# Context-chunk loads moved from the sync engine's queue to the scalar engine's queue in the K/V projection phase

A Trainium2 kernel in raw Bass, reviewed for correctness before it was run.

## The reference

~~~python
import numpy as np
import jax
import jax.numpy as jnp
def _softmax(x, axis=-1):
    return jax.nn.softmax(x, axis=axis)
def _gelu(x):
    return jax.nn.gelu(x, approximate=True)
def _silu(x):
    return jax.nn.silu(x)
def _sigmoid(x):
    return jax.nn.sigmoid(x)
def _layernorm(x, axis=-1, eps=1e-05):
    m = jnp.mean(x, axis=axis, keepdims=True)
    v = jnp.var(x, axis=axis, keepdims=True)
    return (x - m) / jnp.sqrt(v + eps)
def _scatter_add(tgt, idx, src, axis=0):
    return tgt.at[idx].add(src)
def _segment_sum(src, seg, n):
    return jax.ops.segment_sum(src, seg, n)
kernel_name = 'mk_xattn_seq_d1_seqx_r8_61e8bb'
def setup_inputs(seed: int=0):
    np.random.seed(seed)
    _w = jnp.asarray
    def _rec_inputs():
        import jax
        import jax.numpy as jnp
        _rk = jax.random.key(seed)
        x = 7.22e-05 + 1 * jax.random.normal(jax.random.fold_in(_rk, 1), (8, 256, 256), jnp.float32)
        _lenS = 256 - jax.random.randint(jax.random.fold_in(_rk, 7), (8,), 0, max(1, 256 // 4) + 1, jnp.int32)
        _lenS2 = 1601 - jax.random.randint(jax.random.fold_in(_rk, 8), (8,), 0, max(1, 1601 // 4) + 1, jnp.int32)
        _ctx_2048P = jax.random.normal(jax.random.fold_in(_rk, 11), (8, 16, 256), jnp.float32)
        _ctx_2048c = jax.random.dirichlet(jax.random.fold_in(_rk, 511), 0.3 * jnp.ones((16,), jnp.float32), (8, 1601))
        _ctx_2048t = jnp.einsum('bsk,bkd->bsd', _ctx_2048c, _ctx_2048P)
        _ctx_2048t = _ctx_2048t * jax.lax.rsqrt(jnp.mean(jnp.square(_ctx_2048t)) + 1e-12) * 0.953939
        ctx_2048 = 2.81802e-05 + 1.00001 * (_ctx_2048t + 0.3 * jax.random.normal(jax.random.fold_in(_rk, 611), (8, 1601, 256), jnp.float32))
        _validS = jnp.arange(256)[None, :] < _lenS[:, None]
        _validS2 = jnp.arange(1601)[None, :] < _lenS2[:, None]
        _causal = jnp.tril(jnp.ones((256, 256), dtype=bool))
        mask_BxS2_bf1 = jnp.ones((8, 1601), dtype=bool)
        return (x, ctx_2048, mask_BxS2_bf1)
    x, ctx_2048, mask_BxS2_bf1 = _rec_inputs()
    def _L0_xattn_setup():
        import jax, jax.numpy as jnp
        import numpy as np
        D = 256
        H = 16
        HD = D // H
        INNER = 4 * D
        EPS = 1e-05
        def layer_norm(x, w, b):
            mu = jnp.mean(x, axis=-1, keepdims=True)
            var = jnp.mean(jnp.square(x - mu), axis=-1, keepdims=True)
            return (x - mu) * jax.lax.rsqrt(var + EPS) * w + b
        key = jax.random.key(seed)
        ks = jax.random.split(key, 12)
        B, LQ, LK = (4, 128, 256)
        std = 0.02
        inp = {'hidden_states': jax.random.normal(ks[0], (B, LQ, D), jnp.float32), 'encoder_hidden_states': jax.random.normal(ks[1], (B, LK, D), jnp.float32), 'encoder_attention_mask': jnp.ones((B, LK), dtype=bool), 'ln1_w': jnp.ones((D,), jnp.float32), 'ln1_b': jnp.zeros((D,), jnp.float32), 'q_w': jax.random.normal(ks[2], (D, D), jnp.float32) * std, 'q_b': jnp.zeros((D,), jnp.float32), 'k_w': jax.random.normal(ks[3], (D, D), jnp.float32) * std, 'k_b': jnp.zeros((D,), jnp.float32), 'v_w': jax.random.normal(ks[4], (D, D), jnp.float32) * std, 'v_b': jnp.zeros((D,), jnp.float32), 'cproj_w': jax.random.normal(ks[5], (D, D), jnp.float32) * std, 'cproj_b': jnp.zeros((D,), jnp.float32), 'ln2_w': jnp.ones((D,), jnp.float32), 'ln2_b': jnp.zeros((D,), jnp.float32), 'fc_w': jax.random.normal(ks[6], (D, INNER), jnp.float32) * std, 'fc_b': jnp.zeros((INNER,), jnp.float32), 'proj_w': jax.random.normal(ks[7], (INNER, D), jnp.float32) * std, 'proj_b': jnp.zeros((D,), jnp.float32)}
        return inp
    _L0_xattn_all = _L0_xattn_setup()
    _L0_xattn_in = {k: v for k, v in _L0_xattn_all.items() if k in ('ln1_w', 'ln1_b', 'q_w', 'q_b', 'k_w', 'k_b', 'v_w', 'v_b', 'cproj_w', 'cproj_b', 'ln2_w', 'ln2_b', 'fc_w', 'fc_b', 'proj_w', 'proj_b')}
    del _L0_xattn_all
    return {'x': x, 'ctx_2048': ctx_2048, 'mask_BxS2_bf1': mask_BxS2_bf1, 'L0_xattn_ln1_w': _L0_xattn_in['ln1_w'], 'L0_xattn_ln1_b': _L0_xattn_in['ln1_b'], 'L0_xattn_q_w': _L0_xattn_in['q_w'], 'L0_xattn_q_b': _L0_xattn_in['q_b'], 'L0_xattn_k_w': _L0_xattn_in['k_w'], 'L0_xattn_k_b': _L0_xattn_in['k_b'], 'L0_xattn_v_w': _L0_xattn_in['v_w'], 'L0_xattn_v_b': _L0_xattn_in['v_b'], 'L0_xattn_cproj_w': _L0_xattn_in['cproj_w'], 'L0_xattn_cproj_b': _L0_xattn_in['cproj_b'], 'L0_xattn_ln2_w': _L0_xattn_in['ln2_w'], 'L0_xattn_ln2_b': _L0_xattn_in['ln2_b'], 'L0_xattn_fc_w': _L0_xattn_in['fc_w'], 'L0_xattn_fc_b': _L0_xattn_in['fc_b'], 'L0_xattn_proj_w': _L0_xattn_in['proj_w'], 'L0_xattn_proj_b': _L0_xattn_in['proj_b']}
def reference(x, ctx_2048, mask_BxS2_bf1, L0_xattn_ln1_w, L0_xattn_ln1_b, L0_xattn_q_w, L0_xattn_q_b, L0_xattn_k_w, L0_xattn_k_b, L0_xattn_v_w, L0_xattn_v_b, L0_xattn_cproj_w, L0_xattn_cproj_b, L0_xattn_ln2_w, L0_xattn_ln2_b, L0_xattn_fc_w, L0_xattn_fc_b, L0_xattn_proj_w, L0_xattn_proj_b):
    import jax
    import jax.numpy as jnp
    def _L0_xattn_ref(hidden_states, encoder_hidden_states, encoder_attention_mask, ln1_w, ln1_b, q_w, q_b, k_w, k_b, v_w, v_b, cproj_w, cproj_b, ln2_w, ln2_b, fc_w, fc_b, proj_w, proj_b):
        import jax, jax.numpy as jnp
        import numpy as np
        D = 256
        H = 16
        HD = D // H
        INNER = 4 * D
        EPS = 1e-05
        def layer_norm(x, w, b):
            mu = jnp.mean(x, axis=-1, keepdims=True)
            var = jnp.mean(jnp.square(x - mu), axis=-1, keepdims=True)
            return (x - mu) * jax.lax.rsqrt(var + EPS) * w + b
        B, LQ, _ = hidden_states.shape
        LK = encoder_hidden_states.shape[1]
        residual = hidden_states
        x = layer_norm(hidden_states, ln1_w, ln1_b)
        q = (x @ q_w + q_b).reshape(B, LQ, H, HD).transpose(0, 2, 1, 3)
        k = (encoder_hidden_states @ k_w + k_b).reshape(B, LK, H, HD).transpose(0, 2, 1, 3)
        v = (encoder_hidden_states @ v_w + v_b).reshape(B, LK, H, HD).transpose(0, 2, 1, 3)
        scale = 1.0 / np.sqrt(HD).astype(np.float32)
        scores = jnp.einsum('bhqd,bhkd->bhqk', q, k) * scale
        mask = encoder_attention_mask[:, None, None, :]
        mask_value = jnp.finfo(scores.dtype).min
        scores = jnp.where(mask, scores, mask_value)
        attn = jax.nn.softmax(scores, axis=-1)
        out = jnp.einsum('bhqk,bhkd->bhqd', attn, v)
        out = out.transpose(0, 2, 1, 3).reshape(B, LQ, D)
        out = out @ cproj_w + cproj_b
        hidden = out + residual
        residual = hidden
        y = layer_norm(hidden, ln2_w, ln2_b)
        y = jax.nn.gelu(y @ fc_w + fc_b, approximate=True)
        y = y @ proj_w + proj_b
        return residual + y
    x = _L0_xattn_ref(x, ctx_2048, mask_BxS2_bf1, L0_xattn_ln1_w, L0_xattn_ln1_b, L0_xattn_q_w, L0_xattn_q_b, L0_xattn_k_w, L0_xattn_k_b, L0_xattn_v_w, L0_xattn_v_b, L0_xattn_cproj_w, L0_xattn_cproj_b, L0_xattn_ln2_w, L0_xattn_ln2_b, L0_xattn_fc_w, L0_xattn_fc_b, L0_xattn_proj_w, L0_xattn_proj_b)
    return x
_drawn_inputs = setup_inputs
def setup_inputs(seed=0):
    import zlib
    import numpy as np
    out = dict(_drawn_inputs(seed))
    spreads = {'L0_xattn_ln1_w': (1.0, 0.6),
     'L0_xattn_ln1_b': (0.0, 0.8),
     'L0_xattn_q_b': (0.0, 0.8),
     'L0_xattn_k_b': (0.0, 0.8),
     'L0_xattn_v_b': (0.0, 0.1),
     'L0_xattn_cproj_b': (0.0, 0.1),
     'L0_xattn_ln2_w': (1.0, 0.6),
     'L0_xattn_ln2_b': (0.0, 0.735),
     'L0_xattn_fc_b': (0.0, 0.1),
     'L0_xattn_proj_b': (0.0, 0.1)}
    factors = {'L0_xattn_q_w': 8.0, 'L0_xattn_k_w': 8.0}
    for name, (base, spread) in spreads.items():
        noise = np.random.default_rng([zlib.crc32(name.encode()), seed]).standard_normal(out[name].shape)
        drawn = base * np.exp(spread * noise) if base else spread * noise
        out[name] = jnp.asarray(drawn.astype(out[name].dtype))
    for name, factor in factors.items():
        out[name] = (out[name] * factor).astype(out[name].dtype)
    return out
~~~

## The kernel before

This version passed the check below.

Parts that the change does not touch are left out, as marked.

~~~python
from contextlib import ExitStack
import numpy as np
import concourse.bass as bass
from concourse import mybir
F32 = mybir.dt.float32
F32R = mybir.dt.float32r
BF16 = mybir.dt.bfloat16
U8 = mybir.dt.uint8
I32 = mybir.dt.int32
ALU = mybir.AluOpType
ACT = mybir.ActivationFunctionType
AX = mybir.AxisListType
P = 128
B, LQ, LK, D = 8, 256, 1601, 256
H, HD = 16, 16
INNER = 4 * D
KC = D // P
TOK = B * LQ // P
QT = LQ // P
KT = -(-LK // P)
KP = KT * P
TAIL = LK - (KT - 1) * P
HG = 4
SLOTS = H // HG
HM = P // HD
VW = HD + 1
NT = [3, 3, 3, 4]
CH = len(NT)
T0 = [sum(NT[:c]) for c in range(CH)]
NK = [min(LK, (T0[c] + NT[c]) * P) - T0[c] * P for c in range(CH)]
NKE = [n + n % 2 for n in NK]
NKM = max(NKE)
QSTACK = ((0, 3), (3, 2), (5, 1))
ROWS = 6 * HD
MASKROW, MAXROW = ROWS, ROWS + 1
KROWS = ROWS + 4
SCALE = 1.0 / float(np.sqrt(HD))
EPS = 1e-5
MASKED = 1e30
LARGE = 1e30
TG = 512
NTG = B * LQ // TG
TT = TG // P
NI = INNER // P
QG = HG * LQ
PBUF = 4
LAG = 2
MAXSTEPS = [1, 3, 5, 7]
OPENSTEPS = [5, 6, 7, 9]
class Section:
    pass
BLOCKKEYS = [[(q * 256, q, 0, 256) for q in range(QT)]]
ALLKEYS = [[(0, q, k, min(401, LK - k))] for q in range(QT) for k in range(0, LK, 401)]
def build(nc, x, ctx_t, mask, w_kv, w_qc, fc, pj, cols, rows, ident, out):
    stack = ExitStack()
    with stack:
        def sb(name, shape, dt, where=stack):
            return where.enter_context(nc.sbuf_tensor(name, shape, dt))
        def sem(name):
            return stack.enter_context(nc.semaphore(name))
        k_scr = nc.dram_tensor("k_scr", [B, 2, 3, P, KP], BF16).ap()
        v_scr = nc.dram_tensor("v_scr", [B, SLOTS, P, KT * HG * VW], F32).ap()
        q_scr = nc.dram_tensor("q_scr", [B, 2, 3, P, LQ], BF16).ap()
        mask_scr = nc.dram_tensor("mask_scr", [B, LK], BF16).ap()
        some_scr = nc.dram_tensor("some_scr", [1, B], F32).ap()
        S = stack.enter_context(nc.psum_tensor("S", [P, 4, 512], F32))
        O = stack.enter_context(nc.psum_tensor("O", [P, 2, 512], F32))
        MB = stack.enter_context(nc.psum_tensor("MB", [P, 512], F32))
        XB = stack.enter_context(nc.psum_tensor("XB", [P, 512], F32))
# ... lines 70 to 96 left out
        w_lo = sb("w_lo", [P, 2, KC, D], F32R, early)
        cT = sb("cT", [P, 2, KC, NKM], F32, early)
        c_hi = sb("c_hi", [P, CH, KC, NKM], F32R, early)
        c_lo = sb("c_lo", [P, CH, KC, NKM], F32R, early)
# ... lines 101 to 142 left out
        cols_in, rows_in, wkv_in, wqc_in, idn_in, x_in, xrest_in, mask_in = map(
            sem, ("cols_in", "rows_in", "wkv_in", "wqc_in", "idn_in", "x_in", "xrest_in", "mask_in"))
        ctx_in = [sem(f"ctx_in{c}") for c in range(CH)]
        k_out = [sem(f"k_out{i}") for i in range(2)]
        v_out = [sem(f"v_out{i}") for i in range(2)]
# ... lines 148 to 151 left out
        pads_set, w_split, mask_steps = map(sem, ("pads_set", "w_split", "mask_steps"))
        hi_done, lo_done = sem("hi_done"), sem("lo_done")
        k_ready, kh_done, kres_done, km_done, kl_done = map(
            sem, ("k_ready", "kh_done", "kres_done", "km_done", "kl_done"))
# ... lines 156 to 167 left out
        KRES0 = 4
        V0 = 4
        KL0 = OUT0 = 1
        QF0 = 1
        EXP0 = 2
        O0 = 2
        ONE = 1
        def section(name, maxima):
            s = Section()
            s.maxima = maxima
            s.uses = HG * len(maxima) + 1
            s.slot_in = [sem(f"{name}_slot_in{i}") for i in range(SLOTS)]
            s.mrow_in = [sem(f"{name}_mrow_in{i}") for i in range(SLOTS)]
            s.scores_done = sem(f"{name}_scores_done")
            s.exp_done = sem(f"{name}_exp_done")
            s.o_ready = sem(f"{name}_o_ready")
            s.o_taken = sem(f"{name}_o_taken")
            s.max_ready = sem(f"{name}_max_ready")
            s.max_taken = sem(f"{name}_max_taken")
            s.mx_done = sem(f"{name}_mx_done")
            s.m_steps = sem(f"{name}_m_steps")
            s.mrow_done = sem(f"{name}_mrow_done")
            s.x_ready = sem(f"{name}_x_ready")
            s.x_taken = sem(f"{name}_x_taken")
            s.rec_done = sem(f"{name}_rec_done")
            s.h_steps = sem(f"{name}_h_steps")
            s.var_done = sem(f"{name}_var_done")
            s.root_done = sem(f"{name}_root_done")
            s.rstd_steps = sem(f"{name}_rstd_steps")
            s.yn0_done = sem(f"{name}_yn0_done")
            return s
        XU = SLOTS + 2
        LNVAR = 2 * QT + 1
        LNSTEPS = LNVAR + 5
        HEAD = TOK - QT
        first = section("first", BLOCKKEYS)
        whole = section("whole", ALLKEYS)
        def failed(eng):
            eng.wait_ge(flag_done, 1)
            return eng.If(eng.value_load(flag[0:1, 0:1], min_val=0, max_val=1) < 1)
        block = stack.enter_context(nc.Block())
        def v_bank(kt):
            return (O[:, 0, :], O[:, 1, :], MB[:, :], XB[:, :])[kt % 4]
        @block.sync
        def _(sp):
            def load_ctx(b, c):
                sp.dma_start(cT[:, c % 2, :, 0:NK[c]], ctx_t[bass.ds(b, 1), :, :, T0[c] * P:T0[c] * P + NK[c]]
                             .rearrange("o k p t -> p (o k) t")).then_inc(ctx_in[c], 16)
            def store_kv(b, c):
                i, t, n = c % 2, T0[c] * P, NK[c]
                sp.wait_ge(kl_done, KL0 + 2 * (CH * b + c + 1))
                for mt in range(2):
                    sp.dma_start(k_scr[bass.ds(b, 1), mt, :, :, t:t + n].rearrange("o r p t -> p (o r) t"),
                                 kpart[:, i, mt, :, 0:n]).then_inc(k_out[i], 16)
                sp.wait_ge(v_done, V0 + KT * b + T0[c] + NT[c])
                sp.dma_start(v_scr[bass.ds(b, 1), :, :, T0[c] * HG * VW:(T0[c] + NT[c]) * HG * VW]
                             .rearrange("o s p w -> p (o s) w"),
                             vst[:, i, :, 0:NT[c], :].rearrange("p s t w -> p s (t w)")).then_inc(v_out[i], 16)
            sp.sem_inc(q_out, OUT0)
            for i in range(2):
                sp.sem_inc(k_out[i], OUT0)
                sp.sem_inc(v_out[i], OUT0)
            for s_ in (first, whole):
                for s in range(SLOTS):
                    sp.sem_inc(s_.mrow_in[s], ONE)
            sp.dma_start(w_raw[:], w_kv).then_inc(wkv_in, 16)
            load_ctx(0, 0)
            load_ctx(0, 1)
            sp.dma_start(xs[:, 0:QT, :], x[0:QT].rearrange("n p d -> p n d")).then_inc(x_in, 16)
            sp.dma_start(w_qc_s[:], w_qc).then_inc(wqc_in, 16)
            sp.wait_ge(mask_steps, 4)
            sp.dma_start(mask_scr, mk_b[:]).then_inc(mask_out, 16)
            sp.dma_start(some_scr.rearrange("o b -> b o"), some_b[:, 1:2]).then_inc(some_out, 16)
            sp.wait_ge(some_out, 16)
            sp.dma_start(some[:], some_scr[0].partition_broadcast(P)).then_inc(some_in, 16)
            sp.wait_ge(pads_set, 5)
            sp.dma_start(kst[MAXROW:MAXROW + 3, :, :, :].rearrange("p s h t -> p (s h) t"),
                         ones[:].unsqueeze(1).broadcast_to([3, H, KP])).then_inc(ones_in, 16)
            sp.dma_start(qst[MASKROW:MASKROW + 1, :, :, :].rearrange("p s h t -> p (s h) t"),
                         ones[0:1, 0:LQ].unsqueeze(1).broadcast_to([1, H, LQ])).then_inc(ones_in, 16)
            sp.dma_start(xs[:, QT:TOK, :], x[QT:TOK].rearrange("n p d -> p n d")).then_inc(xrest_in, 16)
            def store_q(b):
                for mt in range(2):
                    sp.wait_ge(ql_done, 2 * b + mt + 1)
                    sp.dma_start(q_scr[bass.ds(b, 1), mt].rearrange("o r p q -> p (o r) q"),
                                 qpart[:, mt, :, :]).then_inc(q_out, 16)
            def advance(b, c):
                sp.wait_ge(lo_done, CH * b + c + 1)
                load_ctx(b if c < 2 else b + 1, (c + 2) % CH)
                store_kv(b, c)
            def all_out(batches):
                for i in range(2):
                    sp.wait_ge(k_out[i], OUT0 + 16 * 2 * batches * CH // 2)
                    sp.wait_ge(v_out[i], OUT0 + 16 * batches * CH // 2)
                sp.wait_ge(q_out, OUT0 + 16 * 2 * batches)
            with sp.Fori(0, B - 2) as b:
                for c in range(CH):
                    advance(b, c)
                store_q(b)
            def fill_kv(s_, b, s):
                rows_of = k_scr[bass.ds(b, 1), s // 2].rearrange("o r (d h) t -> (o r d) h t", h=HM)[
                    :, HG * (s % 2):HG * (s % 2) + HG, 0:LK]
                for r0, parts in ((0, 3), (3 * HD, 2), (5 * HD, 1)):
                    sp.dma_start(kst[r0:r0 + parts * HD, s, :, 0:LK], rows_of[0:parts * HD]
                                 ).then_inc(s_.slot_in[s], 16)
                sp.dma_start(kst[MASKROW:MASKROW + 1, s, :, 0:LK],
                             mask_scr[bass.ds(b, 1), :].unsqueeze(1).broadcast_to([1, HG, LK])
                             ).then_inc(s_.slot_in[s], 16)
                sp.dma_start(vsl[:, s, :, :].rearrange("p t w -> p (t w)"),
                             v_scr[bass.ds(b, 1), s].rearrange("o p w -> (o p) w")).then_inc(s_.slot_in[s], 16)
            def fill_q(s_, b, s):
                for part, (g0, ng) in enumerate(QSTACK):
                    sp.dma_start(qst[g0 * HD:(g0 + ng) * HD, s, :, :].rearrange("p h q -> p (h q)"),
                                 q_scr[bass.ds(b, 1), s // 2, part].rearrange("o (d h) q -> o d (h q)", h=HM)[
                                     :, :, QG * (s % 2):QG * (s % 2) + QG].broadcast_to([ng, HD, QG])
                                 ).then_inc(s_.slot_in[s], 16)
            all_out(B - 2)
            sp.wait_ge(mask_out, 16)
            sp.wait_ge(ones_in, 32)
            for c in range(CH):
                advance(B - 2, c)
                if c == 0:
                    fill_kv(first, 0, 0)
                    fill_q(first, 0, 0)
            store_q(B - 2)
            for c in range(CH):
                if c < 2:
                    advance(B - 1, c)
                else:
                    store_kv(B - 1, c)
                if c == 0:
                    fill_kv(first, 0, 1)
                    fill_q(first, 0, 1)
            def send_rows(s_, b, s):
                sp.wait_ge(s_.mrow_done, SLOTS * b + s + 1)
                for part in range(3):
                    r = MAXROW + part
                    sp.dma_start(qst[r:r + 1, s, :, :], mrow[:, s % 2, part, :]).then_inc(s_.mrow_in[s], 16)
            def attention(s_, b, start, final):
                for s in range(SLOTS):
                    if s == 0 or not final:
                        sp.wait_ge(s_.o_ready, ONE + SLOTS * b + s)
                        fill_kv(s_, b if s == 0 else b + 1, (s + 3) % SLOTS)
                        fill_q(s_, b if s == 0 else b + 1, (s + 3) % SLOTS)
                    if start and s == 0:
                        send_rows(s_, b, 1)
                    if s < 2 or not final:
                        send_rows(s_, b if s < 2 else b + 1, (s + 2) % SLOTS)
            send_rows(first, 0, 0)
            store_q(B - 1)
            fill_kv(first, 0, 2)
            fill_q(first, 0, 2)
            all_out(B)
            attention(first, 0, True, False)
            sp.dma_start(fc_raw[:], fc).then_inc(mlpw_in, 16)
            sp.dma_start(pj_raw[:], pj).then_inc(mlpw_in, 16)
            with sp.Fori(1, B - 1) as b:
                attention(first, b, False, False)
            attention(first, B - 1, False, True)
            with failed(sp):
                with sp.Fori(0, B) as b:
                    sp.wait_ge(whole.o_ready, ONE + SLOTS * b)
                    for s in range(SLOTS - 1):
                        fill_kv(whole, b, s)
                        fill_q(whole, b, s)
                    send_rows(whole, b, 0)
                    attention(whole, b, True, True)
            for t in range(TOK):
                sp.wait_ge(ob_done, t + 1)
                sp.dma_start(out[t * P:(t + 1) * P, :], ob[:, t % 2, :]).then_inc(out_done[t % 2], 16)
            for i in range(2):
                sp.wait_ge(out_done[i], 16 * TOK // 2)
        @block.gpsimd
        def _(pool):
            nc.gpsimd.memset(ones[:], 1.0).then_inc(pads_set, 1)
            nc.gpsimd.memset(cT[:, 1, :, NK[-1]:NKM], 0.0).then_inc(pads_set, 1)
            nc.gpsimd.memset(vst[:], 1.0).then_inc(pads_set, 1)
            pool.wait_ge(pads_set, 3)
            nc.gpsimd.memset(vst[64:P, 1, :, NT[-1] - 1, :], 0.0).then_inc(pads_set, 1)
            pool.wait_ge(pads_set, 4)
            nc.gpsimd.memset(kst[:, :, :, LK:KP], 0.0).then_inc(pads_set, 1)
            pool.wait_ge(pads_set, 5)
            nc.gpsimd.memset(vst[64:TAIL, 1, :, NT[-1] - 1, :], 1.0).then_inc(pads_set, 1)
            with pool.Fori(0, B) as b:
                for c in range(CH):
                    pool.wait_ge(hi_done, CH * b + c + 1)
                    n = NKE[c]
                    nc.gpsimd.tensor_tensor(c_lo[:, c, :, 0:n], cT[:, c % 2, :, 0:n], c_hi[:, c, :, 0:n].bitcast(F32),
                                            ALU.subtract).then_inc(lo_done, 1)
            pool.wait_ge(rows_in, 16)
            pool.wait_ge(xn_done, B)
            nc.gpsimd.tensor_tensor(xs[:], xs[:], bc_s.unsqueeze(1).broadcast_to([P, TOK, D]),
                                    ALU.add).then_inc(xb_done, 1)
            pool.wait_ge(mlpw_in, 32)
            nc.gpsimd.tensor_copy(fc_hi[:], fc_raw[:]).then_inc(mlpw_hi, 1)
            nc.gpsimd.tensor_copy(pj_hi[:], pj_raw[:]).then_inc(mlpw_hi, 1)
            pool.wait_ge(mlpw_hi, 2)
            nc.gpsimd.tensor_tensor(fc_lo[:], fc_raw[:], fc_hi[:].bitcast(F32), ALU.subtract).then_inc(mlpw_lo, 1)
            nc.gpsimd.tensor_tensor(pj_lo[:], pj_raw[:], pj_hi[:].bitcast(F32), ALU.subtract).then_inc(mlpw_lo, 1)
            for c in range(NTG):
                pool.wait_ge(yhi_done, c + 1)
                if c >= 2:
                    pool.wait_ge(fc_ready, NI * (c - 1))
                nc.gpsimd.tensor_tensor(y_lo[:, c % 2], yT[:, c % 2], y_hi[:, c % 2].bitcast(F32),
                                        ALU.subtract).then_inc(ylo_done, 1)
        @block.scalar
        def _(act):
            act.dma_start(mk_u[:], mask).then_inc(mask_in, 16)
            act.dma_start(cols_s[:], cols).then_inc(cols_in, 16)
            act.dma_start(rows_s[:], rows.partition_broadcast(P)).then_inc(rows_in, 16)
            act.dma_start(idn[:], ident).then_inc(idn_in, 16)
            def high(b, c):
                act.wait_ge(ctx_in[c], 16 * (b + 1))
                if not isinstance(b, int) or b > 0:
                    act.wait_ge(v_ready, KT * (b - 1) + T0[c] + NT[c])
                nc.scalar.activation(c_hi[:, c, :, 0:NKE[c]], cT[:, c % 2, :, 0:NKE[c]], ACT.Copy
                                     ).then_inc(hi_done, 1)
            def k_parts(b, c):
                i, n = c % 2, NK[c]
                act.wait_ge(k_out[i], OUT0 + 16 * 2 * (2 * b + c // 2))
                for mt in range(2):
                    j = 2 * c + mt
                    act.wait_ge(k_ready, 2 * CH * b + j + 1)
                    nc.scalar.activation(kpart[:, i, mt, 0, 0:n], S[:, j % 4, 0:n], ACT.Identity,
                                         bias=bk_s[:, mt:mt + 1]).then_inc(kh_done, 1)
                if c == CH - 1:
                    x_t(b)
                for mt in range(2):
                    act.wait_ge(kres_done, KRES0 + 2 * (CH * b + c) + mt + 1)
                    nc.scalar.activation(kpart[:, i, mt, 1, 0:n], kres[:, mt, 0:n], ACT.Copy).then_inc(km_done, 1)
            def x_t(b):
                act.wait_ge(xt_ready, b + 1)
                for k in range(KC):
                    nc.scalar.activation(xT[:, k, :], S[:, 0, k * LQ:(k + 1) * LQ], ACT.Identity,
                                         bias=ln1_b[:, k:k + 1], scale=ln1_w[:, k:k + 1]).then_inc(xt_done, 1)
            def q_parts(b):
                act.wait_ge(q_out, OUT0 + 16 * 2 * b)
                for mt in range(2):
                    act.wait_ge(qf_done, QF0 + 2 * b + mt + 1)
                    nc.scalar.activation(qpart[:, mt, 0, :], qf[:, mt, :], ACT.Copy).then_inc(qh_done, 1)
                for mt in range(2):
                    act.wait_ge(qres_done, 2 * b + mt + 1)
                    nc.scalar.activation(qpart[:, mt, 1, :], qres[:, mt, :], ACT.Copy).then_inc(qm_done, 1)
            def x_root(b):
                act.wait_ge(ln_steps, LNSTEPS * b + LNVAR)
                nc.scalar.activation(xrs[:, 1, :], xrs[:, 0, :], ACT.Sqrt).then_inc(root_done, 1)
            act.wait_ge(cols_in, 16)
            act.wait_ge(pads_set, 6)
            for c in range(2):
                high(0, c)
            for c in range(2):
                high(0, c + 2)
                k_parts(0, c)
            with act.Fori(0, B - 1) as b:
                x_root(b)
                for c in range(2):
                    high(b + 1, c)
                    k_parts(b, c + 2)
                q_parts(b)
                for c in range(2):
                    high(b + 1, c + 2)
                    k_parts(b + 1, c)
            x_root(B - 1)
            for c in range(2, CH):
                k_parts(B - 1, c)
            q_parts(B - 1)
            assert PBUF >= LAG + 2 and (SLOTS * KT) % PBUF == 0 and (SLOTS * KT) % 2 == 0
            def attention(s_, b):
                for n in range(SLOTS * KT):
                    act.wait_ge(s_.scores_done, SLOTS * KT * b + n + 1)
                    nc.scalar.activation(pr[:, n % PBUF, :], S[:, 2 * (n % 2):2 * (n % 2) + 2, :]
                                         .rearrange("p a n -> p (a n)"), ACT.Exp).then_inc(s_.exp_done, 1)
            def root(s_, i, t0, t1):
                act.wait_ge(s_.var_done, i + 1)
                nc.scalar.activation(rs[:, 1, t0:t1], rs[:, 0, t0:t1], ACT.Sqrt).then_inc(s_.root_done, 1)
            act.sem_inc(first.exp_done, EXP0)
            act.sem_inc(whole.exp_done, EXP0)
            with act.Fori(0, B) as b:
                attention(first, b)
            root(first, 0, 0, TOK - QT)
            root(first, 1, TOK - QT, TOK)
            with failed(act):
                with act.Fori(0, B) as b:
                    attention(whole, b)
                root(whole, 0, 0, TOK)
            def y_t(c):
                for k in range(KC):
                    act.wait_ge(yt_ready, KC * c + k + 1)
                    if c >= 2:
                        act.wait_ge(ylo_done, c - 1)
                    nc.scalar.activation(yT[:, c % 2, k, :], (MB, XB)[k][:, :], ACT.Identity,
                                         bias=ln2_b[:, k:k + 1], scale=ln2_w[:, k:k + 1]).then_inc(yt_done, 1)
            act.wait_ge(mlpw_lo, 2)
            y_t(0)
            for c in range(NTG):
                for i in range(NI):
                    j = NI * c + i
                    act.wait_ge(fc_ready, j + 1)
                    if j >= 2:
                        act.wait_ge(glo_done, j - 1)
                    nc.scalar.activation(g[:, j % 2, :], S[:, j % 4, :], ACT.Gelu_apprx_tanh,
                                         bias=fcb_s[:, i:i + 1]).then_inc(g_done, 1)
                    if i == 4 and c + 1 < NTG:
                        y_t(c + 1)
        @block.vector
        def _(dve):
            dve.sem_inc(kres_done, KRES0)
            dve.sem_inc(kl_done, KL0)
# ... lines 476 to 491 left out
            nc.vector.tensor_scalar(mk_b[:], mk_f[:], some_b[:, 0:1], MASKED, ALU.subtract, ALU.mult
                                    ).then_inc(mask_steps, 1)
            nc.vector.tensor_scalar(some_b[:, 1:2], some_b[:, 0:1], SCALE, None, ALU.mult).then_inc(mask_steps, 1)
            def k_rest(b, c):
                i, n = c % 2, NK[c]
                dve.wait_ge(kl_done, KL0 + 2 * (CH * b + c))
                for mt in range(2):
# ... lines 499 to 503 left out
            def k_low(b, c):
                i, n = c % 2, NK[c]
                for mt in range(2):
                    dve.wait_ge(km_done, 2 * (CH * b + c) + mt + 1)
                    nc.vector.tensor_tensor(kpart[:, i, mt, 2, 0:n], kres[:, mt, 0:n], kpart[:, i, mt, 1, 0:n],
                                            ALU.subtract).then_inc(kl_done, 1)
            def v_tiles(b, c):
                dve.wait_ge(v_out[c % 2], OUT0 + 16 * (2 * b + c // 2))
                for t in range(NT[c]):
                    kt = T0[c] + t
                    m = TAIL if kt == KT - 1 else P
                    dve.wait_ge(v_ready, KT * b + kt + 1)
                    if c == CH - 1 and t == NT[c] - 1:
                        q_full(b)
                    nc.vector.tensor_tensor(
# ... lines 519 to 533 left out
            def x_sums(b):
# ... lines 535 to 537 left out
                for q in range(QT):
                    nc.vector.bn_stats(xst[:, q, :], xs[:, bass.ds(QT * b + q, 1), :]).then_inc(ln_steps, 1)
            def x_moments(b):
                for q in range(QT):
                    nc.vector.bn_aggr(xmv[:, q, :], xst[:, q, :]).then_inc(ln_steps, 1)
                dve.wait_ge(ln_steps, LNSTEPS * b + 2 * QT)
                nc.vector.tensor_scalar(xrs[:, 0, :], xmv[:, :, 1], EPS, None, ALU.add).then_inc(ln_steps, 1)
            def x_normalise(b):
                newton([xrs[:, i, :] for i in range(4)], ln_steps, LNSTEPS * b + LNVAR, root_done, b + 1)
                for q in range(QT):
                    last = nc.vector.tensor_scalar(xn[:, q, :], xs[:, bass.ds(QT * b + q, 1), :].rearrange("p o d -> p (o d)"),
                                                   xmv[:, q, 0:1], xrs[:, 2, q:q + 1], ALU.subtract, ALU.mult)
                last.then_inc(xn_done, 1)
            def q_full(b):
                dve.wait_ge(some_in, 16)
                dve.wait_ge(q_ready, b + 1)
                for mt in range(2):
                    nc.vector.tensor_scalar(qf[:, mt, :], S[:, 1, mt * LQ:(mt + 1) * LQ], bq_s[:, mt:mt + 1],
                                            some[:, bass.ds(b, 1)], ALU.add, ALU.mult).then_inc(qf_done, 1)
            def q_rest(b):
                for mt in range(2):
# ... lines 559 to 568 left out
            def batch(b, final):
                for c in range(CH):
                    opening = final and c == CH - 1
                    k_rest(b, c)
                    if c == 1:
# ... lines 574 to 592 left out
            def variances(s_, t0, t1, steps):
                dve.wait_ge(s_.rstd_steps, steps)
                nc.vector.tensor_scalar(rs[:, 0, t0:t1], mv2[:, t0:t1, 1], EPS, None, ALU.add).then_inc(s_.var_done, 1)
            def normalise(dst, src, mv, t, done, read):
                if t >= 2:
# ... lines 598 to 602 left out
            def maxima_of(s_, n, s, h):
                for i, products in enumerate(s_.maxima):
                    use = s_.uses * n + h * len(s_.maxima) + i
                    dve.wait_ge(s_.max_ready, use + 1)
                    if s_ is first:
                        nc.vector.tensor_reduce(mx[:, s % 2, :, h], MB[:, :].rearrange("p (q k) -> p q k", q=QT),
                                                AX.X, ALU.max, negate=True).then_inc(s_.max_taken, 1)
                    else:
                        _, q, k, w = products[0]
                        nc.vector.tensor_reduce(mxp[:, q, h, i % 4:i % 4 + 1], MB[:, 0:w], AX.X, ALU.max
                                                ).then_inc(s_.max_taken, 1)
                if s_ is whole and h == HG - 1:
                    dve.wait_ge(s_.max_taken, ONE + s_.uses * n + HG * len(s_.maxima))
                    nc.vector.tensor_reduce(mx[:, s % 2], mxp[:], AX.X, ALU.max, negate=True
                                            ).then_inc(s_.mx_done, 1)
            def max_rows(s_, n, b, s):
                dve.wait_ge(s_.max_ready, s_.uses * (n + 1))
                dve.wait_ge(s_.mrow_in[(s + 2) % SLOTS], ONE + 16 * 3 * (b if s < 2 else b + 1))
                hi, mi, lo = (mrow[:, s % 2, part, :] for part in range(3))
                nc.vector.tensor_copy(hi, MB[0:HG, 0:LQ]).then_inc(s_.m_steps, 1)
# ... lines 623 to 647 left out
            def hidden(s_, b):
                dve.wait_ge(s_.x_ready, XU * b + SLOTS + 2)
                rows_ = bass.ds(QT * b, QT)
                nc.vector.tensor_tensor(hid[:, rows_, :], XB[:, :].rearrange("p (q d) -> p q d", q=QT),
                                        xs[:, rows_, :], ALU.add).then_inc(s_.x_taken, 1)
                dve.wait_ge(s_.x_taken, ONE + XU * (b + 1))
                for q in range(QT):
                    last = nc.vector.bn_stats(st[:, bass.ds(QT * b + q, 1), :], hid[:, bass.ds(QT * b + q, 1), :])
                last.then_inc(s_.h_steps, 1)
            def attention(s_, b, start, final):
                for s in range(SLOTS):
                    n = SLOTS * b + s
                    b2 = b if s < 2 else b + 1
                    s2 = (s + 2) % SLOTS
                    before = not (start and s == 0)
                    ahead = s < 2 or not final
                    if start and s == 0:
                        prepare(s_, b, 1)
                    if ahead:
# ... lines 667 to 671 left out
                    if before:
                        divide(s_, b if s else b - 1, n - 1, (s - 1) % SLOTS)
                    if ahead:
                        maxima_of(s_, n + 2, s2, 2)
                        maxima_of(s_, n + 2, s2, 3)
                    if before and s == 0:
                        take_att_t(s_, b - 1)
                    if ahead:
                        max_rows(s_, n + 2, b2, s2)
                    if before and s == 0:
                        hidden(s_, b - 1)
            def finish(s_, b):
# ... lines 684 to 737 left out
            for c in range(NTG):
                for i in range(NI):
# ... lines 740 to 743 left out
                    nc.vector.tensor_tensor(g_lo[:, i, :], g[:, j % 2, :], g_hi[:, i, :].bitcast(F32), ALU.subtract
                                            ).then_inc(glo_done, 1)
                    if i == 1 and c + 1 < NTG:
                        normalise(yn, hid, mv2, c + 1, yn_done, yt_ready)
                    if i == 6 and c + 1 < NTG:
                        y_high(c + 1)
                for t in range(TT):
# ... lines 751 to 759 left out
        def _(pe):
# ... lines 761 to 765 left out
            def batch(b, final):
                for c in range(CH):
                    opening = final and c == CH - 1
                    n = NKE[c]
                    pe.wait_ge(lo_done, CH * b + c + 1)
                    for mt in range(2):
                        j = 2 * c + mt
# ... lines 773 to 794 left out
                    for t in range(NT[c]):
                        kt = T0[c] + t
                        m = TAIL if kt == KT - 1 else P
                        if kt == KT - 1:
                            pe.wait_ge(wqc_in, 16)
# ... lines 800 to 806 left out
                            last.then_inc(q_ready, 1)
                        pe.wait_ge(v_done, KT * b + (V0 if kt == 0 else kt if kt < 4 else kt + 1))
                        cut = slice(t * P, t * P + m)
                        product3(v_bank(kt)[0:m, 0:D], [(c_hi[:, c, k, cut], c_lo[:, c, k, cut]) for k in range(KC)],
                                 [(w_hi[:, 1, k, :], w_lo[:, 1, k, :]) for k in range(KC)]).then_inc(v_ready, 1)
                        if opening and t == 0:
                            maxima_of(first, 0, 0, 0, 3)
                            max_rows(first, 0, 0)
                            pe.wait_ge(first.max_taken, ONE + first.uses)
            def turn(dst, src, t, normed, taken, ready):
                for i in range(TT):
                    pe.wait_ge(normed, TT * max(t - 1, 0) + i + 1)
                    for k in range(KC):
                        if t >= 1 and i == 0:
                            pe.wait_ge(taken, KC * (t - 1) + k + 1)
                        last = nc.tensor.transpose(dst[k][:, i * P:(i + 1) * P],
# ... lines 823 to 881 left out
            def attention(s_, b, start, final):
                for s in range(SLOTS):
                    n = SLOTS * b + s
                    b2 = b if s < 2 else b + 1
                    s2 = (s + 2) % SLOTS
                    before = not (start and s == 0)
                    ahead = s < 2 or not final
                    opening = start and s == 0
                    steps, rows_step = (OPENSTEPS, KT - 2) if opening else (MAXSTEPS, 9)
                    for kt in range(KT):
                        scores(s_, b, s, kt)
                        if opening and kt < HG:
                            maxima_of(s_, n + 1, b, 1, kt)
                        if opening and kt == HG:
                            max_rows(s_, n + 1, 1)
                        if ahead and kt in steps:
                            maxima_of(s_, n + 2, b2, s2, steps.index(kt))
                        if before and kt == 4:
                            turn_o(s_, b if s else b - 1, n - 1, (s - 1) % SLOTS)
                        if before and s == 0 and kt == 8:
                            turn_att(s_, b - 1)
                        if ahead and kt == rows_step:
                            max_rows(s_, n + 2, s2)
                        if before and s == 0 and kt == 11:
                            project(s_, b - 1)
                        if kt >= LAG:
                            values(s_, b, s, kt - LAG)
                        elif before:
                            values(s_, b if s else b - 1, (s - 1) % SLOTS, KT + kt - LAG)
            def finish(s_, b):
                for kt in range(KT - LAG, KT):
# ... lines 913 to 951 left out
            for c in range(NTG):
                pe.wait_ge(ylo_done, c + 1)
                for i in range(NI):
# ... lines 955 to 958 left out
                    product3(S[:, j % 4, :], [(fc_hi[:, k, cut], fc_lo[:, k, cut]) for k in range(KC)],
                             [(y_hi[:, c % 2, k, :], y_lo[:, c % 2, k, :]) for k in range(KC)]).then_inc(fc_ready, 1)
                    if i == 3 and c + 1 < NTG:
                        turn((MB[:, :], XB[:, :]), yn, c + 1, yn_done, yt_done, yt_ready)
                for t in range(TT):
# ... lines 964 to 966 left out
                    for i in range(NI):
# ... lines 968 to 970 left out
                        for m, (w, v) in enumerate(((g_hi, pj_hi), (g_hi, pj_lo), (g_lo, pj_hi))):
                            last = nc.tensor.matmul(O[:, n % 2, 0:D], w[:, i, cut], v[:, i, :],
                                                    start=i == 0 and m == 0, stop=i == NI - 1 and m == 2)
                    last.then_inc(pj_ready, 1)
def kernel(x, ctx_2048, mask_BxS2_bf1, **w):
# ... lines 976 to 985 left out
    arrays = {
        "x": con(np.asarray(x).reshape(TOK, P, D)),
        "ctx_t": con(np.asarray(ctx_2048).transpose(0, 2, 1).reshape(B, KC, P, LK)),
        "mask": con(np.asarray(mask_BxS2_bf1)).view(np.uint8),
        "w_kv": con(np.stack([chunks(by_width(w["k_w"])), chunks(w["v_w"])], 1)),
# ... lines 991 to 999 left out
    aps = {n: nc.dram_tensor(f"in_{n}", a.shape, mybir.dt.from_np(a.dtype), kind="ExternalInput").ap()
           for n, a in arrays.items()}
    out = nc.dram_tensor("out", [B * LQ, D], F32, kind="ExternalOutput").ap()
# ... lines 1003 to 1006 left out
~~~

## The change

The sync engine used to issue each context-chunk load after the first two through `advance`, in the same stream as the K, V and Q stores, so a load could sit behind a store's wait. The change lifts `load_ctx` out to take an engine and lets the scalar engine issue all loads after the first two from inside `k_parts`. Each load follows the wait on `k_ready`, which already implies that the chunk's high and low parts have been taken from `cT`, so no separate `lo_done` wait is needed. In its `Fori(0, B - 2)` loop the sync engine is left with stores only.

~~~diff
--- before.py
+++ after.py
@@ -207,13 +207,13 @@
             return eng.If(eng.value_load(flag[0:1, 0:1], min_val=0, max_val=1) < 1)
         block = stack.enter_context(nc.Block())
         def v_bank(kt):
             return (O[:, 0, :], O[:, 1, :], MB[:, :], XB[:, :])[kt % 4]
+        def load_ctx(eng, b, c):
+            eng.dma_start(cT[:, c % 2, :, 0:NK[c]], ctx_t[bass.ds(b, 1), :, :, T0[c] * P:T0[c] * P + NK[c]]
+                          .rearrange("o k p t -> p (o k) t")).then_inc(ctx_in[c], 16)
         @block.sync
         def _(sp):
-            def load_ctx(b, c):
-                sp.dma_start(cT[:, c % 2, :, 0:NK[c]], ctx_t[bass.ds(b, 1), :, :, T0[c] * P:T0[c] * P + NK[c]]
-                             .rearrange("o k p t -> p (o k) t")).then_inc(ctx_in[c], 16)
             def store_kv(b, c):
                 i, t, n = c % 2, T0[c] * P, NK[c]
                 sp.wait_ge(kl_done, KL0 + 2 * (CH * b + c + 1))
                 for mt in range(2):
@@ -230,10 +230,10 @@
             for s_ in (first, whole):
                 for s in range(SLOTS):
                     sp.sem_inc(s_.mrow_in[s], ONE)
             sp.dma_start(w_raw[:], w_kv).then_inc(wkv_in, 16)
-            load_ctx(0, 0)
-            load_ctx(0, 1)
+            load_ctx(sp, 0, 0)
+            load_ctx(sp, 0, 1)
             sp.dma_start(xs[:, 0:QT, :], x[0:QT].rearrange("n p d -> p n d")).then_inc(x_in, 16)
             sp.dma_start(w_qc_s[:], w_qc).then_inc(wqc_in, 16)
             sp.wait_ge(mask_steps, 4)
             sp.dma_start(mask_scr, mk_b[:]).then_inc(mask_out, 16)
@@ -250,20 +250,16 @@
                 for mt in range(2):
                     sp.wait_ge(ql_done, 2 * b + mt + 1)
                     sp.dma_start(q_scr[bass.ds(b, 1), mt].rearrange("o r p q -> p (o r) q"),
                                  qpart[:, mt, :, :]).then_inc(q_out, 16)
-            def advance(b, c):
-                sp.wait_ge(lo_done, CH * b + c + 1)
-                load_ctx(b if c < 2 else b + 1, (c + 2) % CH)
-                store_kv(b, c)
             def all_out(batches):
                 for i in range(2):
                     sp.wait_ge(k_out[i], OUT0 + 16 * 2 * batches * CH // 2)
                     sp.wait_ge(v_out[i], OUT0 + 16 * batches * CH // 2)
                 sp.wait_ge(q_out, OUT0 + 16 * 2 * batches)
             with sp.Fori(0, B - 2) as b:
                 for c in range(CH):
-                    advance(b, c)
+                    store_kv(b, c)
                 store_q(b)
             def fill_kv(s_, b, s):
                 rows_of = k_scr[bass.ds(b, 1), s // 2].rearrange("o r (d h) t -> (o r d) h t", h=HM)[
                     :, HG * (s % 2):HG * (s % 2) + HG, 0:LK]
@@ -284,18 +280,15 @@
             all_out(B - 2)
             sp.wait_ge(mask_out, 16)
             sp.wait_ge(ones_in, 32)
             for c in range(CH):
-                advance(B - 2, c)
+                store_kv(B - 2, c)
                 if c == 0:
                     fill_kv(first, 0, 0)
                     fill_q(first, 0, 0)
             store_q(B - 2)
             for c in range(CH):
-                if c < 2:
-                    advance(B - 1, c)
-                else:
-                    store_kv(B - 1, c)
+                store_kv(B - 1, c)
                 if c == 0:
                     fill_kv(first, 0, 1)
                     fill_q(first, 0, 1)
             def send_rows(s_, b, s):
@@ -381,16 +374,18 @@
                 if not isinstance(b, int) or b > 0:
                     act.wait_ge(v_ready, KT * (b - 1) + T0[c] + NT[c])
                 nc.scalar.activation(c_hi[:, c, :, 0:NKE[c]], cT[:, c % 2, :, 0:NKE[c]], ACT.Copy
                                      ).then_inc(hi_done, 1)
-            def k_parts(b, c):
+            def k_parts(b, c, load):
                 i, n = c % 2, NK[c]
                 act.wait_ge(k_out[i], OUT0 + 16 * 2 * (2 * b + c // 2))
                 for mt in range(2):
                     j = 2 * c + mt
                     act.wait_ge(k_ready, 2 * CH * b + j + 1)
                     nc.scalar.activation(kpart[:, i, mt, 0, 0:n], S[:, j % 4, 0:n], ACT.Identity,
                                          bias=bk_s[:, mt:mt + 1]).then_inc(kh_done, 1)
+                    if mt == 0 and load:
+                        load_ctx(act, *load)
                 if c == CH - 1:
                     x_t(b)
                 for mt in range(2):
                     act.wait_ge(kres_done, KRES0 + 2 * (CH * b + c) + mt + 1)
@@ -416,21 +411,21 @@
             for c in range(2):
                 high(0, c)
             for c in range(2):
                 high(0, c + 2)
-                k_parts(0, c)
+                k_parts(0, c, (0, c + 2))
             with act.Fori(0, B - 1) as b:
                 x_root(b)
                 for c in range(2):
                     high(b + 1, c)
-                    k_parts(b, c + 2)
+                    k_parts(b, c + 2, (b + 1, c))
                 q_parts(b)
                 for c in range(2):
                     high(b + 1, c + 2)
-                    k_parts(b + 1, c)
+                    k_parts(b + 1, c, (b + 1, c + 2))
             x_root(B - 1)
             for c in range(2, CH):
-                k_parts(B - 1, c)
+                k_parts(B - 1, c, None)
             q_parts(B - 1)
             assert PBUF >= LAG + 2 and (SLOTS * KT) % PBUF == 0 and (SLOTS * KT) % 2 == 0
             def attention(s_, b):
                 for n in range(SLOTS * KT):
~~~

## The check

The check is the build for the chip, then a run in the instruction-level simulator with its race detector on. The run must end, and the outputs must be finite and agree with the reference within bounds. The ways it can end:

A. it passes
B. a data race: two accesses to the same memory (SBUF, PSUM or DRAM) that nothing orders, a PSUM bank conflict among them
C. a semaphore race: a wait that different increments can meet, or an increment or clear that is not ordered with a wait and can change what the wait sees
D. deadlock or hang: instructions wait on each other for ever, whether the build finds the cycle, the simulator stops, or the run times out
E. NaN or inf turns up in an output or on the way
F. wrong values: finite, but they differ from the reference by more than the check allows
G. a read of memory that was never written or still holds another tile's data, or an access out of bounds
H. the build refuses the kernel: no space, an operand or instruction that the hardware rules do not allow, or a check of the builder such as low-precision accumulation
I. the chip stops the program with an error

## The review, before the run

**Who issues each load now.** Sync issues only `load_ctx(sp, 0, 0)` and `load_ctx(sp, 0, 1)`. `advance` is gone, so every other chunk comes from `load_ctx(act, *load)` in `k_parts`.

**Counts.** `ctx_in[0]` and `ctx_in[1]` get one load each from sync and seven from the loop's `(b + 1, c)`. `ctx_in[2]` and `ctx_in[3]` get one each from the prologue and seven from `(b + 1, c + 2)`. That is 8 × 16 each, which matches `act.wait_ge(ctx_in[c], 16 * (b + 1))` for b up to 7. Totals are right.

**Reuse of `cT`.** The load into half `c % 2` follows `act.wait_ge(k_ready, 2 * CH * b + j + 1)` with j = 2c. PE raises that only after `pe.wait_ge(lo_done, CH * b + c + 1)`. GpSimd raises `lo_done` after reading `cT`, itself behind `hi_done`. Both readers of the old chunk are therefore finished, and there is no race on `cT`.

**Pad column.** NK = 384, 384, 384, 449 and NKM = 450. The memset column 449 of half 1 is never touched by a load.

**Order inside the scalar stream (least trusted place).** A raw block runs an engine's instructions in program order. The Trainium skill (DMA: Bandwidth & Descriptors) says a semaphore wait is held on the issuing sequencer before dispatch, so a DMA written after a blocked wait is not issued. The prologue is:

`for c in range(2): high(0, c + 2)` then `k_parts(0, c, (0, c + 2))`.

1. `high(0, 0)` and `high(0, 1)` pass on the two sync loads, so `hi_done` = 2.
2. `high(0, 2)` waits for `ctx_in[2]` ≥ 16.
3. The only load of chunk 2 for batch 0 is in `k_parts(0, 0, (0, 2))`, the next call on the same engine. `ctx_in[2]` is 0 and has no other incrementer for batch 0.

The scalar engine waits for a DMA that it would issue itself only after the wait. In the old version sync issued that load after `lo_done` ≥ 1, which needs only `high(0, 0)`, so this order was harmless.

**What the other engines do.**
- GpSimd finishes two low parts and stops at `hi_done` ≥ 3.
- PE can start on chunks 0 and 1, but the scalar engine never evacuates K.
- DVE gets no `kh_done`, so no K residual follows.
- Sync reaches `store_kv(0, 0)` and needs `kl_done` ≥ 3, while only `KL0` = 1 is present.

None of them issues a context load, so nothing frees the scalar engine.

**The same inversion in the loop.** `high(b + 1, c)` waits for `ctx_in[c]` ≥ 16(b + 2). The load `(b + 1, c)` is in the `k_parts(b, c + 2, ...)` just after it. The second inner loop does the same with `(b + 1, c + 2)`. All four sites are reversed. Calling `high` after the matching `k_parts` at each site would put every load ahead of its wait.

**Other suspicions.**
- Build: the load keeps its access pattern and dtype; the scalar queue already issues plain DMAs; `b + 1` is an ordinary loop expression there.
- Semaphore race: `ctx_in[0]` and `ctx_in[1]` are now raised from two queues, but a second load would follow the first through `high`, `lo_done` and `k_ready`.
- Stores: `store_kv` keeps its own `kl_done` and `v_done` waits, so dropping its `lo_done` wait loses no ordering.
- Numerics and layouts are untouched.
- Nothing executed before the stall differs from the passing version, so no race, NaN or uninitialised read should come first.

A 1%, B 1%, C 1%, D 95%, E 0%, F 0%, G 1%, H 1%, I 0%.

Forecast: D.

## The result

The version deadlocked.

~~~text
DeadlockException: Deadlock detected!
simulate(): machine quiescent with 23 timeline(s) still parked — deadlock:
  core 0 I-1649: parked on SemWait { wait: SyncWait { sync_type: semaphore, id: 130, ant_name: Some("kh_done"), wait_mode: sem_ge_imm, wait_value: Some(1), wait_reg: None }, receive_overhead_ns: 7 }
  core 0 I-1651: parked on DeviceAcquire { device: Engine { engine: DVE, component: WAIT_STAGE }, role: OTHER, parts: DeviceParts { mask: 65535, mode: 0 } }
  core 0 I-1653: parked on DeviceAcquire { device: Engine { engine: DVE, component: WAIT_STAGE }, role: OTHER, parts: DeviceParts { mask: 65535, mode: 0 } }
  core 0 I-1655: parked on DeviceAcquire { device: Engine { engine: DVE, component: WAIT_STAGE }, role: OTHER, parts: DeviceParts { mask: 65535, mode: 0 } }
  core 0 I-1657: parked on DeviceAcquire { device: Engine { engine: DVE, component: WAIT_STAGE }, role: OTHER, parts: DeviceParts { mask: 65535, mode: 0 } }
  core 0 I-3687: parked on DeviceAcquire { device: Engine { engine: PE, component: WAIT_STAGE }, role: OTHER, parts: DeviceParts { mask: 65535, mode: 0 } }
  core 0 I-3687: parked on SemWait { wait: SyncWait { sync_type: semaphore, id: 135, ant_name: Some("v_done"), wait_mode: sem_ge_reg, wait_value: None, wait_reg: Some("PE_tmp_3684") }, receive_overhead_ns: 29 }
  core 0 I-3688: parked on DeviceAcquire { device: Engine { engine: PE, component: WAIT_STAGE }, role: OTHER, parts: DeviceParts { mask: 65535, mode: 0 } }
  core 0 I-3689: parked on DeviceAcquire { device: Engine { engine: PE, component: WAIT_STAGE }, role: OTHER, parts: DeviceParts { mask: 65535, mode: 0 } }
  core 0 I-3690: parked on DeviceAcquire { device: Engine { engine: PE, component: WAIT_STAGE }, role: OTHER, parts: DeviceParts { mask: 65535, mode: 0 } }
  core 0 I-3691: parked on DeviceAcquire { device: Engine { engine: PE, component: WAIT_STAGE }, role: OTHER, parts: DeviceParts { mask: 65535, mode: 0 } }
  core 0 I-3692: parked on DeviceAcquire { device: Engine { engine: PE, component: WAIT_STAGE }, role: OTHER, parts: DeviceParts { mask: 65535, mode: 0 } }
  core 0 I-3694: parked on DeviceAcquire { device: Engine { engine: PE, component: WAIT_STAGE }, role: OTHER, parts: DeviceParts { mask: 65535, mode: 0 } }
  core 0 I-770: parked on SemWait { wait: SyncWait { sync_type: semaphore, id: 127, ant_name: Some("hi_done"), wait_mode: sem_ge_reg, wait_value: None, wait_reg: Some("Pool_tmp_767") }, receive_overhead_ns: 35 }
  core 0 I-772: parked on DeviceAcquire { device: Engine { engine: Pool, component: WAIT_STAGE }, role: OTHER, parts: DeviceParts { mask: 65535, mode: 0 } }
[cut]
~~~

## The repair

A later version passed the same check. Against the failing version:

~~~diff
--- before.py
+++ after.py
@@ -402,32 +402,35 @@
                     nc.scalar.activation(qpart[:, mt, 0, :], qf[:, mt, :], ACT.Copy).then_inc(qh_done, 1)
                 for mt in range(2):
                     act.wait_ge(qres_done, 2 * b + mt + 1)
                     nc.scalar.activation(qpart[:, mt, 1, :], qres[:, mt, :], ACT.Copy).then_inc(qm_done, 1)
             def x_root(b):
                 act.wait_ge(ln_steps, LNSTEPS * b + LNVAR)
                 nc.scalar.activation(xrs[:, 1, :], xrs[:, 0, :], ACT.Sqrt).then_inc(root_done, 1)
             act.wait_ge(cols_in, 16)
             act.wait_ge(pads_set, 6)
-            for c in range(2):
-                high(0, c)
-            for c in range(2):
-                high(0, c + 2)
-                k_parts(0, c, (0, c + 2))
+            high(0, 0)
+            high(0, 1)
+            k_parts(0, 0, (0, 2))
+            high(0, 2)
+            k_parts(0, 1, (0, 3))
+            high(0, 3)
             with act.Fori(0, B - 1) as b:
                 x_root(b)
-                for c in range(2):
-                    high(b + 1, c)
-                    k_parts(b, c + 2, (b + 1, c))
+                k_parts(b, 2, (b + 1, 0))
+                high(b + 1, 0)
+                k_parts(b, 3, (b + 1, 1))
+                high(b + 1, 1)
                 q_parts(b)
-                for c in range(2):
-                    high(b + 1, c + 2)
-                    k_parts(b + 1, c, (b + 1, c + 2))
+                k_parts(b + 1, 0, (b + 1, 2))
+                high(b + 1, 2)
+                k_parts(b + 1, 1, (b + 1, 3))
+                high(b + 1, 3)
             x_root(B - 1)
             for c in range(2, CH):
                 k_parts(B - 1, c, None)
             q_parts(B - 1)
             assert PBUF >= LAG + 2 and (SLOTS * KT) % PBUF == 0 and (SLOTS * KT) % 2 == 0
             def attention(s_, b):
                 for n in range(SLOTS * KT):
                     act.wait_ge(s_.scores_done, SLOTS * KT * b + n + 1)
                     nc.scalar.activation(pr[:, n % PBUF, :], S[:, 2 * (n % 2):2 * (n % 2) + 2, :]
~~~

## Why

**The lines.** The scalar prologue of the failing version runs:

- `for c in range(2): high(0, c)`
- then, for each c in 0 and 1, `high(0, c + 2)` followed by `k_parts(0, c, (0, c + 2))`

The waiter comes first. `high(0, 2)` begins with `act.wait_ge(ctx_in[c], 16 * (b + 1))`, which for chunk 2 of batch 0 is `ctx_in[2]` ≥ 16.

The holder comes second. The only load that raises `ctx_in[2]` for batch 0 is `load_ctx(act, *load)` in `k_parts(0, 0, (0, 2))`, the next call in the same stream. The scalar engine therefore waits for a DMA that stands behind its own wait. `ctx_in[2]` stays at 0.

In the passing version sync issued this load in `advance(0, 0)` after `lo_done` ≥ 1. From the scalar stream that needs nothing past `high(0, 0)`, so the scalar order did no harm there.

**How the message follows.**

- `high(0, 0)` and `high(0, 1)` raise `hi_done` to 2. GpSimd does two subtracts and needs 3 for the next. The list shows the Pool engine parked on `hi_done`.
- PE gets `lo_done` = 2 and can form the K products of chunks 0 and 1. No scalar instruction evacuates them, because `k_parts(0, 0, …)` is never reached. The list shows `kh_done` parked at `wait_value: Some(1)`, with DVE instructions queued behind, so not one K activation had completed.
- PE is parked on `v_done`. If `v_done` starts at `V0` = 4, tiles 0 to 3 need 4, 1, 2 and 3 and pass, and tile 4 needs 5. Tile 4 is the second tile of chunk 1, which agrees with chunks 0 and 1 being all that PE ever got.

**The repair.** In the prologue `k_parts(0, 0, (0, 2))` now precedes `high(0, 2)`, and `k_parts(0, 1, (0, 3))` precedes `high(0, 3)`. Each load can be reached: `k_ready` for chunk 0 needs `lo_done` ≥ 1 and for chunk 1 needs ≥ 2, and both follow from `high(0, 0)` and `high(0, 1)`.

The same swap in the Fori body is also needed. There `high(b + 1, c)` stood before the `k_parts(b, c + 2, (b + 1, c))` that loads its chunk, and `high(b + 1, c + 2)` before `k_parts(b + 1, c, (b + 1, c + 2))`.

This is a cure. No wait is removed or lowered, `hi_done` still rises in chunk order, and each `ctx_in` still gets eight loads.

Writing the Python loops out call by call is form only, since they unroll anyway. Swapping the two calls inside the loops would give the same stream (not run).

**Not settled.** No parked line of the scalar engine or of sync is among the 15 printed of the 23; the rest are cut. The `hi_done` and `v_done` thresholds are in registers and not printed. The place of the scalar stall is read from the code.

## On a chip

The chip would hang too: the waiting instruction and the DMA that would satisfy it sit in one engine's stream, in that order, and in the printed code nothing outside that stream raises `ctx_in[2]`. The Trainium skill (Debugging Trainium Hangs) lists an unsatisfiable set of semaphore waits as a cause of kernel hangs, and the order itself rests on the code; no chip run is shown.

## The review in hindsight

The forecast was right. The deciding step was listing, for `ctx_in[2]`, every line that raises it, and then placing that line against `high(0, 2)` in the scalar stream. Correct totals (eight loads per semaphore) had not closed the question; the order on the first trip did. The predicted state of the other engines agrees with the parked list: `hi_done` short for GpSimd and no `kh_done` for DVE.

One flaw is real. The review says "All four sites are reversed", but the code has three places where a `high` precedes its loading `k_parts`: the prologue loop and two inner loops of the Fori body. With two trips each they make six pairs. The remedy it gives, `high` after the matching `k_parts`, is the one the repair uses.

## What to carry to other kernels

When a DMA's issue moves from a helper engine's queue into the stream of the engine that waits for it, check that each issue stands before its wait in that stream, starting with the first trip. Matching totals of increments and waits do not show this. For each wait, list every line that raises the semaphore; if an increment that the wait still needs can come only from later in the same engine's stream, the wait can never end. The order of calls that was harmless with a separate issuer has to be rechecked in the prologue and in every loop body.
